# A change to a kernel

A Trainium2 kernel in raw Bass. Each change is traced through the code before it is run; then its result is given, and at the end why.

## The inputs

From the reference program:

~~~python
kernel_name = 'mk_adaln_d1_jaxref_r8_5ae1de'
~~~

The reference program's inputs, by name, type and shape:

~~~text
L0_attn_input_tensor: float32 [4, 1024, 128]
L0_attn_attention_mask: int32 [8, 512]
L0_attn_Wq: float32 [128, 128]
L0_attn_bq: float32 [128]
L0_attn_Wk: float32 [128, 128]
L0_attn_bk: float32 [128]
L0_attn_Wv: float32 [128, 128]
L0_attn_bv: float32 [128]
L0_attn_Wd: float32 [128, 128]
L0_attn_bd: float32 [128]
L0_attn_gamma: float32 [128]
L0_attn_beta: float32 [128]
L0_ffn_W_exp: float32 [128, 512]
L0_ffn_b_exp: float32 [512]
L0_ffn_up_weights: float32 [9, 256, 2, 2]
L0_ffn_up_bias: float32 [512]
L0_ffn_down_weights: float32 [9, 256, 2, 2]
L0_ffn_W_con: float32 [512, 128]
L0_ffn_b_con: float32 [128]
L0_ffn_down_bias: float32 [128]
L0_c: float32 [4, 128]
L0_wmod: float32 [128, 768]
~~~

## The kernel

This version passes the check below. Parts that the changes do not touch are left out, as marked.

~~~python
from contextlib import ExitStack
import concourse.bass as bass
from concourse import mybir
ALU = mybir.AluOpType
ACT = mybir.ActivationFunctionType
AX_X = mybir.AxisListType.X
AX_XY = mybir.AxisListType.XY
F32 = mybir.dt.float32
BF16 = mybir.dt.bfloat16
P = 128
TILES = 4
LN_EPS = 1e-5
ATTN_LN_EPS = 1e-12
ATTN_EPS = 1e-6
GATE_FLOOR = 0.25
def adaln_block_kernel(nc, x_in, Wq, bq, Wk, bk, Wv, bv, Wd, bd, gamma, beta, W_exp, b_exp, up_w, up_bias,
                       down_w, W_con, b_con, down_bias, c_in, wmod, out):
    B, S, D = x_in.shape
    HID = W_exp.shape[1]
    CH = HID // P
    NS = up_w.shape[0]
# ... lines 22 to 24 left out
    assert D == P and PER_B == 2 and CH == 4 and NS == 9 and GROUPS == 8
    SMALL = NS - 2
    x_v = x_in.rearrange("b (p j) d -> p b j d", p=P)
    out_v = out.rearrange("b (p j) d -> p b j d", p=P)
    with ExitStack() as ctx:
        def sb(name, shape, dt=F32):
            return ctx.enter_context(nc.sbuf_tensor(name, shape, dt))
        def sem(name):
            return ctx.enter_context(nc.semaphore(name))
        bank = [ctx.enter_context(nc.psum_tensor(f"bank{i}", [P, 512], F32)) for i in range(8)]
# ... lines 35 to 42 left out
        ident = sb("ident", [P, P])
# ... lines 44 to 46 left out
        bits = sb("bits", [P, SMALL])
        nbits = sb("nbits", [P, SMALL])
# ... lines 49 to 53 left out
        cols = sb("cols", [P, 7])
        bexp_s = sb("bexp_s", [P, CH])
# ... lines 56 to 67 left out
        gamma_rep = sb("gamma_rep", [P, D])
        beta_rep = sb("beta_rep", [P, D])
# ... lines 70 to 75 left out
        bsum = sb("bsum", [P, 1])
        scale_rep = sb("scale_rep", [P, B, D])
        shift_rep = sb("shift_rep", [P, B, D])
        ga_rep = sb("ga_rep", [P, B, D])
        ga_sign = sb("ga_sign", [P, B, D])
        ga_abs = sb("ga_abs", [P, B, D])
        gg_rep = sb("gg_rep", [P, B, D])
        gbeta_rep = sb("gbeta_rep", [P, B, D])
# ... lines 84 to 90 stand in the diff
        t_mat = sb("t_mat", [P, 2, CH, HID])
        wexp_s = sb("wexp_s", [P, HID])
        wexpT = sb("wexpT", [P, CH, D])
        wcon_s = sb("wcon_s", [P, CH, D])
        w_up = sb("w_up", [P, HID])
        w_down = sb("w_down", [P, CH, D])
        b_up = sb("b_up", [P, CH])
        bn1 = sb("bn1", [P, 2, TILES, 6])
# ... lines 99 to 103 left out
        gs = sb("gs", [P, B, D + 1])
        gT = sb("gT", [P, B, D])
        ks_row = sb("ks_row", [1, B, D])
        ks_eps = sb("ks_eps", [P, B])
        ks_diag = sb("ks_diag", [P, B, D])
# ... lines 109 to 128 left out
        reps_in = sem("reps_in")
# ... lines 130 to 132 left out
        raw_in = [sem(f"raw_in{i}") for i in range(2)]
# ... lines 134 to 137 left out
        bits_step = sem("bits_step")
# ... lines 139 to 154 left out
        mod_rep = sem("mod_rep")
        rep_copied = sem("rep_copied")
        ga_copied = sem("ga_copied")
        gate_step = sem("gate_step")
        gate_ready = sem("gate_ready")
        gate_b = sem("gate_b")
        bias_step = sem("bias_step")
        bias_ready = sem("bias_ready")
# ... lines 163 to 169 stand in the diff
        ln1_stats = sem("ln1_stats")
        ln1_pool = sem("ln1_pool")
        ln1_scale = sem("ln1_scale")
        n1a_ready = sem("n1a_ready")
        n1v_ready = sem("n1v_ready")
        r_half = sem("r_half")
        r_ready = sem("r_ready")
        n1T_ready = sem("n1T_ready")
# ... lines 178 to 183 left out
        g_saved = sem("g_saved")
        gT_mm = sem("gT_mm")
        gT_saved = sem("gT_saved")
        ks_mm = sem("ks_mm")
        ks_saved = sem("ks_saved")
        ks_eps_ready = sem("ks_eps_ready")
        ks_diag_ready = sem("ks_diag_ready")
        ksrep_mm = sem("ksrep_mm")
        ksrep_saved = sem("ksrep_saved")
# ... lines 193 to 195 left out
        m_saved = sem("m_saved")
        wexpT_mm = sem("wexpT_mm")
        wexpT_saved = sem("wexpT_saved")
        wup_mm = sem("wup_mm")
        wup_saved = sem("wup_saved")
        bup_mm = sem("bup_mm")
        bup_saved = sem("bup_saved")
        td_mm = sem("td_mm")
        td_saved = sem("td_saved")
# ... lines 205 to 233 left out
        def tiles(buf, g, w=D):
            return buf[:, bass.ds(g * TILES, TILES), 0:w]
        def used(eng, s, value):
            if not isinstance(value, int) or value > 0:
                eng.wait_ge(s, value)
        def apart(eng):
            eng.nop(nofuse=True)
        def bc(ap, shape):
            return ap.to_broadcast(shape)
        def per_tile(rep, b):
# ... lines 244 to 265 stand in the diff
                if t == NS - 1:
                    return t_mat[:, i, :, :].rearrange("p c n -> p (c n)")
                return prod[:, i, 4 * n - 8:8 * n - 8]
            for t in stages:
                if t == 0:
                    w = raw[:, i, 0:8].rearrange("p (k o i) -> p k i o", k=2, o=2)
                    for k in range(2):
                        ins = eng.tensor_copy(part(0).rearrange("p (k i o) -> p k i o", k=2, i=2)[:, k], w[:, k])
                    ins.then_inc(prod_step[i], 1)
                elif t == 1:
                    eng.wait_ge(prod_step[i], 1)
                    w = raw[:, i, 8:16].rearrange("p (l o i) -> p i o l", o=2, i=2)
                    for h in range(2):
                        ins = eng.tensor_tensor(
                            part(1).rearrange("p (h c o l) -> p h c o l", h=2, c=2, o=2)[:, h],
                            bc(part(0).rearrange("p (h c l) -> p h c l", h=2, c=2)[:, h].unsqueeze(2), [P, 2, 2, 2]),
                            bc(w[:, h].unsqueeze(1), [P, 2, 2, 2]), ALU.mult)
# ... lines 283 to 289 stand in the diff
                                      bc(fsel[:, i, 2 ** (t + 1):2 ** (t + 2)].rearrange("p (o l) -> p o l", o=2)
                                         .unsqueeze(1), [P, CH, 2, 2 ** t]),
                                      ALU.mult).then_inc(t_ready[i] if t == NS - 1 else prod_step[i], 1)
        block = ctx.enter_context(nc.Block())
        @block.sync
        def _(sp):
            sp.dma_start(x[:, 0:4, :], x_v[:, 0, 0:4, :]).then_inc(x_ld[0], 16)
            sp.dma_start(x[:, 4:8, :], x_v[:, 0, 4:8, :]).then_inc(x_ld[1], 16)
# ... lines 298 to 300 left out
            sp.dma_start(bd_rep[:, :], bass.AP(tensor=bd.tensor, offset=bd.offset, ap=[[0, P], [1, D]])).then_inc(bd_in, 16)
# ... lines 302 to 305 left out
            for i, w in enumerate((up_w, down_w)):
                sp.dma_start(raw[:, i, 0:16].rearrange("p (t n) -> p t n", t=2),
                             bass.AP(tensor=w.tensor, offset=w.offset,
                                     ap=[[8, P], [2 * HID, 2], [1, 8]])).then_inc(raw_in[i], 16)
                for t in range(2, NS):
                    at, n = region(t)
                    src = bass.AP(tensor=w.tensor, offset=w.offset + t * HID * 2,
                                  ap=[[n, 2 ** (8 - t)], [0, 2 ** (t - 1)], [1, n]])
                    sp.dma_start(raw[:, i, at:at + n], src).then_inc(raw_in[i], 16)
# ... lines 315 to 317 left out
            sp.dma_start(bexp_s[:, :], b_exp.rearrange("(p c) -> p c", c=CH)).then_inc(ffn_in, 16)
            for i, v in enumerate((b_con, down_bias)):
                sp.dma_start(fb_row[:, i:i + 1], v.rearrange("(d a) -> d a", a=1)).then_inc(ffn_in, 16)
            for dst, v in ((gamma_rep, gamma), (beta_rep, beta)):
                sp.dma_start(dst[:, :], bass.AP(tensor=v.tensor, offset=v.offset,
                                                ap=[[0, P], [1, D]])).then_inc(reps_in, 16)
            def store(b, k):
                g = 2 * b + k
                sp.wait_ge(out_ready, g + 1)
                sp.dma_start(out_v[:, bass.ds(b, 1), 4 * k:4 * k + 4, :].squeeze(1),
# ... lines 328 to 333 left out
        def _(pool):
            pool.memset(ident[:, :], 0.0).then_inc(id_zero, 1)
            pool.wait_ge(id_zero, 1)
            pool.affine_select(out=ident[:, :], in_=ident[:, :], compare_op=ALU.not_equal, fill=1.0, base=0,
# ... lines 338 to 345 left out
            def ln1(b):
                s = slice(8 * b, 8 * b + 8)
                pool.wait_ge(ln1_stats, 2 * b + 2)
                pool.tensor_tensor(ve1[:, s], mv1[:, s, 1], eps1[:, :], ALU.add).then_inc(ln1_pool, 1)
                pool.tensor_scalar(nm1[:, s], mv1[:, s, 0], -1.0, None, ALU.mult).then_inc(ln1_pool, 1)
# ... lines 351 to 353 left out
                pool.tensor_tensor(nb1[:, s], nm1[:, s], rs1[:, s], ALU.mult).then_inc(ln1_scale, 1)
# ... lines 355 to 366 left out
            def step_a(b, k):
                g = 2 * b + k
                pool.wait_ge(n1a_ready, g + 1)
                pool.wait_ge(n1v_ready, g + 1)
                apart(pool)
                pool.tensor_tensor(tiles(r, g), n1[:, k, :, :], per_tile(scale_rep, b), ALU.mult).then_inc(r_half, 1)
                pool.wait_ge(r_half, g + 1)
                apart(pool)
                pool.tensor_tensor(tiles(r, g), tiles(r, g), per_tile(shift_rep, b), ALU.add).then_inc(r_ready, 1)
            step_a(0, 0)
            step_a(0, 1)
            ln1(2)
            step_a(1, 0)
            step_a(1, 1)
            ln1(3)
# ... lines 382 to 395 stand in the diff
                apart(pool)
                pool.tensor_tensor(qk[:, :, :], tiles(q, g), per_tile(ks_rep, b), ALU.mult).then_inc(qks_ready, 1)
            def step_b(b, k, attn=True, prev=True, more=True):
                g = 2 * b + k
                if prev:
                    bp = b - 1 + k
                    pool.wait_ge(nh_ready, g)
                    apart(pool)
                    pool.tensor_tensor(nh[:, 1 - k, :, :], nh[:, 1 - k, :, :], per_tile(gg_rep, bp),
                                       ALU.mult).then_inc(nhg_ready, 1)
                if more:
                    if k == 0:
                        divisor(b, 1)
                    else:
                        divisor(b + 1, 0)
                if attn:
                    pool.tensor_tensor(tiles(x, g), tiles(x, g), per_tile(gbeta_rep, b), ALU.add).then_inc(xb_ready, 1)
                lo, hi = (0 if attn else 4), (8 if prev else 4)
                if attn:
                    pool.wait_ge(ln2_stats, g + 1)
                if prev:
                    pool.wait_ge(ln3_stats, g)
                    used(pool, n3_ready, g - 1)
                used(pool, nh_ready, g - 1)
                pool.tensor_tensor(ve[:, lo:hi], mv[:, k, lo:hi, 1], eps23[:, lo:hi], ALU.add).then_inc(ln_pool, 1)
                pool.tensor_scalar(nm[:, lo:hi], mv[:, k, lo:hi, 0], -1.0, None, ALU.mult).then_inc(ln_pool, 1)
                pool.wait_ge(ln_pool, 3 * g + 2)
                pool.tensor_tensor(rs[:, k, lo:hi], ve[:, lo:hi], power[:, lo:hi], ALU.pow).then_inc(ln_pool, 1)
                pool.wait_ge(ln_pool, 3 * g + 3)
# ... lines 425 to 430 stand in the diff
                step_b(b, 0)
                step_b(b, 1)
            step_b(B - 1, 0)
            step_b(B - 1, 1, more=False)
            step_b(B, 0, attn=False, more=False)
        @block.scalar
        def _(sc_e):
            sc_e.dma_start(c4[:, :], c_in).then_inc(c_ld, 16)
# ... lines 439 to 445 left out
            sc_e.copy(wT[:, :, :], bank[1][:, :].rearrange("p (a b) -> p a b", a=4)).then_inc(wT_copied, 1)
            def norm1(b, k):
# ... lines 448 to 451 left out
                apart(sc_e)
                for t in range(2):
                    s = g * TILES + t
                    ins = sc_e.activation(n1[:, k, t, :], x[:, bass.ds(s, 1), :].squeeze(1), ACT.Identity,
                                          bias=nb1[:, bass.ds(s, 1)], scale=rs1[:, bass.ds(s, 1)])
                ins.then_inc(n1a_ready, 1)
            def shift_scale(b, k):
# ... lines 459 to 461 left out
                apart(sc_e)
                sc_e.activation(hT[:, k, :], bank[k][:, :], ACT.Identity, bias=modc[:, 0, bass.ds(b, 1)],
                                scale=modc[:, 1, bass.ds(b, 1)]).then_inc(hT_ready, 1)
# ... lines 465 to 474 left out
            def step_a(b, k, norm=True):
                g = 2 * b + k
                shift_scale(b, k)
                if norm:
                    norm1(b + 1, k)
                if not isinstance(b, int) or g > 0:
                    exps(b - 1 + k, 1 - k)
# ... lines 482 to 484 left out
            step_a(0, 0)
            sc_e.wait_ge(gates_mm, 2)
            for b in range(B):
                ins = sc_e.copy(ga_rep[:, b, :], bank[6 + b // 2][:, b % 2 * D:b % 2 * D + D])
                ins.then_inc(ga_copied, 1)
            sc_e.nop().then_inc(g_saved, 1)
            step_a(0, 1)
            with sc_e.Fori(1, B - 1) as b:
# ... lines 493 to 501 stand in the diff
                sc_e.wait_ge(td_mm, ic + 1)
                sc_e.copy(t_down[:, ic, :].rearrange("q (p c) -> q c p", c=CH),
                          bank[7 - ic % 2][:, :].rearrange("q (c p) -> q c p", c=CH)).then_inc(td_saved, 1)
            sc_e.wait_ge(gT_mm, 1)
# ... lines 506 to 513 stand in the diff
                g = 2 * b + k
                sc_e.wait_ge(qnT_mm, g + 1)
                used(sc_e, attn_mm, g - 1)
                sc_e.copy(qT[:, k, :], bank[0][:, :]).then_inc(qT_ready, 1)
            def norm2(b, k):
                g = 2 * b + k
                sc_e.wait_ge(ln_scale, g + 1)
                used(sc_e, x1_ready, g - 1)
                for t in range(TILES):
# ... lines 523 to 525 left out
            def ffn_in_T(b, k):
# ... lines 527 to 529 left out
                apart(sc_e)
                sc_e.activation(h3T[:, k, :], bank[2][:, :], ACT.Identity, bias=modc[:, 3, bass.ds(b, 1)],
                                scale=modc[:, 4, bass.ds(b, 1)]).then_inc(h3T_ready, 1)
            def gelu(b, k, c):
# ... lines 534 to 537 left out
                sc_e.activation(act[:, k, c, :], bank[3 + c % 3][:, :], ACT.Gelu,
                                bias=b_up[:, c:c + 1]).then_inc(gelu_done, 1)
            def gate_y(b, k):
# ... lines 541 to 543 left out
                apart(sc_e)
                sc_e.activation(yT[:, k, :], bank[6][:, :], ACT.Identity, bias=gbc[:, 1, bass.ds(b, 1)],
                                scale=gbc[:, 0, bass.ds(b, 1)]).then_inc(yT_ready, 1)
            def step_b(b, k, attn=True, ffn=True, last=True):
                if ffn:
                    ffn_in_T(b - 1, k)
                if attn:
                    attn_T(b, k)
                if last:
                    gate_y(b - 2 + k, 1 - k)
                if ffn:
                    for c in range(CH - 1):
                        gelu(b - 1, k, c)
                if attn:
                    norm2(b, k)
                if ffn:
                    gelu(b - 1, k, CH - 1)
            attn_T(0, 0)
# ... lines 562 to 570 stand in the diff
            step_b(1, 1)
            with sc_e.Fori(2, B) as b:
                step_b(b, 0)
                step_b(b, 1)
            step_b(B, 0, attn=False)
            step_b(B, 1, attn=False)
            gate_y(B - 1, 1)
        @block.vector
        def _(dve):
# ... lines 580 to 590 left out
            for t in range(SMALL):
                v = ident[:, :].rearrange("p (a i l) -> p a i l", i=2, l=2 ** t)[:, :, 1, :]
                ins = dve.reduce_sum(bits[:, t:t + 1], v, AX_XY)
            ins.then_inc(bits_step, 1)
            dve.wait_ge(bits_step, 1)
            dve.tensor_scalar(nbits[:, :], bits[:, :], -1.0, 1.0, ALU.mult, ALU.add).then_inc(bits_step, 1)
            stats1(0)
            dve.wait_ge(silu_exp, 1)
            dve.tensor_scalar(sig[:, 1, :], sig[:, 0, :], 1.0, None, ALU.add).then_inc(silu_step, 1)
# ... lines 600 to 602 left out
            dve.tensor_tensor(sc[:, :], bank[0][:, 0:B], sig[:, 2, :], ALU.mult).then_inc(sc_ready, 1)
# ... lines 604 to 609 left out
            for j in (1, 4):
                ins = dve.tensor_scalar(modc[:, j, :], modc[:, j, :], 1.0, None, ALU.add)
            ins.then_inc(modc_ready, 1)
            dve.wait_ge(cols_ready, 1)
            dve.tensor_copy(cols[:, :], bank[3][:, 0:7]).then_inc(cols_copied, 1)
            dve.wait_ge(cols_copied, 1)
            dve.tensor_scalar(bias_1[:, :], cols[:, 0:2], 1.0, None, ALU.add).then_inc(bias_step, 1)
# ... lines 617 to 626 left out
            def norm1(b, k):
# ... lines 628 to 631 left out
                apart(dve)
                for t in range(2, TILES):
                    s = g * TILES + t
                    ins = dve.tensor_scalar(n1[:, k, t, :], x[:, bass.ds(s, 1), :].squeeze(1),
                                            rs1[:, bass.ds(s, 1)], nb1[:, bass.ds(s, 1)], ALU.mult, ALU.add)
# ... lines 637 to 643 left out
            dve.wait_ge(vb_mm, 1)
            dve.wait_ge(bv_in, 16)
            dve.tensor_tensor(vb_row[:, :], bv_row[:, :], bank[2][0:1, 0:D], ALU.subtract).then_inc(vb_ready, 1)
            dve.wait_ge(bd_in, 16)
            for b in range(B):
                dve.wait_ge(mod_rep, b // 2 + 1)
                m = bank[6 + b // 2][:, b % 2 * 2 * D:][:, 0:2 * D]
                dve.tensor_scalar(scale_rep[:, b, :], m[:, D:2 * D], 1.0, None, ALU.add).then_inc(rep_copied, 1)
# ... lines 652 to 657 stand in the diff
                for h in range(2):
                    dve.wait_ge(exp_ready, 2 * g + h + 1)
                    em = e[:, h, :].rearrange("p (t w d) -> p t w d", t=2, w=2)
                    pv = bank[2 + 2 * k + h][:, :].rearrange("p (t w d) -> p t w d", t=2, w=2)
                    dve.tensor_tensor(kf[:, k, 2 * h:2 * h + 2, :], em[:, :, 1, :], pv[:, :, 1, :], ALU.max)
                    dve.tensor_tensor(q[:, bass.ds(TILES * g + 2 * h, 2), :], em[:, :, 0, :], pv[:, :, 0, :],
                                      ALU.max).then_inc(phi_ready, 1)
            def save_g(b):
                dve.wait_ge(sums_done, 2 * b + 4)
                dve.tensor_copy(gs[:, bass.ds(b, 1), :].squeeze(1), bank[6][:, 0:D + 1]).then_inc(g_saved, 1)
            def step_a(b, k, norm=True):
                g = 2 * b + k
                if norm:
                    norm1(b + 1, k)
                if not isinstance(b, int) or g > 0:
                    phi(b - 1 + k, 1 - k)
            step_a(0, 0)
# ... lines 675 to 687 stand in the diff
                                     op0=ALU.mult, op1=ALU.max).then_inc(gate_step, 1)
            dve.wait_ge(gate_step, 2)
            dve.tensor_scalar(ga_abs[:, :, :], ga_abs[:, :, :], GATE_FLOOR, None, ALU.max).then_inc(gate_step, 1)
# ... lines 691 to 698 stand in the diff
            dve.scalar_tensor_tensor(out=gbw[:, 1, :], in0=modc[:, 5, :], scalar=-1.0, in1=modc[:, 5, :],
                                     op0=ALU.mult, op1=ALU.max).then_inc(gate_b, 1)
            dve.wait_ge(gate_b, 3)
            dve.tensor_scalar(gbw[:, 2, :], gbw[:, 1, :], GATE_FLOOR, None, ALU.max).then_inc(gate_b, 1)
            dve.wait_ge(gate_b, 4)
            dve.scalar_tensor_tensor(out=gbc[:, 0, :], in0=gbw[:, 0, :], scalar=-1.0, in1=gbw[:, 2, :],
# ... lines 705 to 721 stand in the diff
                              bc(head_mask[:, :].unsqueeze(1), [P, B, P]), ALU.mult).then_inc(kv_saved, 1)
            def divide(b, k):
                g = 2 * b + k
                dve.wait_ge(qks_ready, g + 1)
                used(dve, z_ready, g)
                dve.reduce_sum(den[:, :], qk[:, :, :].rearrange("p t (h e) -> p (t h) e", e=HD), AX_X).then_inc(den_ready, 1)
                dve.wait_ge(den_ready, g + 1)
                used(dve, qn_ready, g)
# ... lines 730 to 732 left out
                dve.tensor_tensor(qn[:, k, :, :].rearrange("p t (h e) -> p (t h) e", e=HD),
                                  tiles(q, g).rearrange("p t (h e) -> p (t h) e", e=HD),
                                  bc(z[:, :].unsqueeze(2), [P, TILES * HEADS, HD]), ALU.mult).then_inc(qn_ready, 1)
            def step_b(b, k, attn=True, prev=True, more=True, norm=True, final=True):
                g = 2 * b + k
                if prev:
                    dve.wait_ge(nhg_ready, g)
                    dve.wait_ge(xb_ready, g)
                    dve.tensor_tensor(tiles(x, g - 1), nh[:, 1 - k, :, :], tiles(x, g - 1), ALU.add).then_inc(x1_ready, 1)
                    dve.wait_ge(x1_ready, g)
                    used(dve, ln3_stats, g - 1)
                    for t in range(TILES):
                        ins = dve.bn_stats(bn3[:, t, :], x[:, bass.ds(TILES * (g - 1) + t, 1), :].squeeze(1))
                    ins.then_inc(bn3_done, 1)
                    dve.wait_ge(bn3_done, g)
                    for t in range(TILES):
                        ins = dve.bn_aggr(mv[:, k, 4 + t, :], bn3[:, t, :])
                    ins.then_inc(ln3_stats, 1)
                if attn:
                    dve.wait_ge(attn_mm, g + 1)
                    dve.wait_ge(r_ready, g + 1)
                    used(dve, nh_ready, g - 1)
                    dve.tensor_tensor(hs[:, k, :, :], bank[1][:, :].rearrange("p (t d) -> p t d", t=TILES),
                                      tiles(r, g), ALU.add).then_inc(hs_ready, 1)
                    dve.wait_ge(hs_ready, g + 1)
                    used(dve, ln2_stats, g)
                    for t in range(TILES):
                        ins = dve.bn_stats(bn2[:, t, :], hs[:, k, t, :])
                    ins.then_inc(bn2_done, 1)
                    dve.wait_ge(bn2_done, g + 1)
                    for t in range(TILES):
                        ins = dve.bn_aggr(mv[:, k, t, :], bn2[:, t, :])
                    ins.then_inc(ln2_stats, 1)
                if more:
                    if k == 0:
                        divide(b, 1)
                    else:
                        divide(b + 1, 0)
                if final:
                    dve.wait_ge(y_mm, g - 2)
                    dve.tensor_tensor(tiles(x, g - 3), bank[7][:, :].rearrange("p (t d) -> p t d", t=TILES),
                                      tiles(x, g - 3), ALU.add).then_inc(out_ready, 1)
                if norm:
                    dve.wait_ge(ln_scale, g + 1)
                    used(dve, n3T_mm, g - 2)
                    for t in range(TILES):
# ... lines 779 to 789 stand in the diff
                step_b(b, 0)
                step_b(b, 1)
            step_b(B - 1, 0)
            step_b(B - 1, 1, more=False)
            step_b(B, 0, attn=False, more=False)
            step_b(B, 1, attn=False, prev=False, more=False, norm=False)
            step_b(B + 1, 0, attn=False, prev=False, more=False, norm=False)
        @block.tensor
        def _(pe):
            pe.wait_ge(id_ready, 1)
            pe.wait_ge(c_ld, 16)
            pe.transpose(bank[0][:, 0:B], c4[:, :], ident[0:B, 0:B]).then_inc(cT_ready, 1)
# ... lines 802 to 815 left out
            pe.transpose(bank[3][:, 0:7], rows[:, :], ident[0:7, 0:7]).then_inc(cols_ready, 1)
            pe.wait_ge(w_in, 64)
            for i in range(4):
                ins = pe.transpose(bank[1][:, i * P:(i + 1) * P], w_raw[:, i, :], ident[:, :])
            ins.then_inc(wT_ready, 1)
            def transposes1(b, k):
# ... lines 822 to 825 left out
                for t in range(TILES):
                    ins = pe.transpose(bank[k][:, t * P:(t + 1) * P], n1[:, k, t, :], ident[:, :])
# ... lines 828 to 839 left out
            def sums(b, k):
# ... lines 841 to 843 left out
                if k == 0:
                    pe.wait_ge(g_saved, b + 1)
                for t in range(TILES):
                    ins = pe.matmul(bank[6][:, 0:D + 1], kf[:, k, t, :], r[:, bass.ds(TILES * g + t, 1), :].squeeze(1),
                                    start=(k == 0 and t == 0), stop=(k == 1 and t == TILES - 1))
                ins.then_inc(sums_done, 1)
            def step_a(b, k):
                g = 2 * b + k
                transposes1(b + k, 1 - k)
                qk_product(b, k)
                if not isinstance(b, int) or b > 0:
                    sums(b - 1, k)
            transposes1(0, 0)
            pe.wait_ge(bias_step, 5)
            for w in range(2):
                ins = pe.transpose(bank[4][0:3, w * D:(w + 1) * D], bias_p[:, w, :], ident[:, :])
# ... lines 860 to 862 left out
            pe.matmul(bank[2][0:1, 0:D], cols[:, 2:3], wT[:, 2, :], start=True, stop=True).then_inc(vb_mm, 1)
# ... lines 864 to 875 left out
            step_a(0, 1)
            with pe.Fori(1, B - 1) as b:
                step_a(b, 0)
                step_a(b, 1)
            step_a(B - 1, 0)
            pe.wait_ge(ffn_in, 80)
            pe.wait_ge(ga_copied, B)
            for c in range(CH):
                ins = pe.transpose(bank[7][:, c * P:(c + 1) * P],
                                   wexp_s[:, :].rearrange("d (p c) -> d c p", c=CH)[:, c], ident[:, :])
            ins.then_inc(wexpT_mm, 1)
            qk_product(B - 1, 1)
            sums(B - 2, 1)
            sums(B - 1, 0)
# ... lines 890 to 896 stand in the diff
                    ins = pe.transpose(bank[7 - ic % 2][:, c * P:(c + 1) * P], t_mat[:, 1, c, ic * P:(ic + 1) * P],
                                       ident[:, :])
                ins.then_inc(td_mm, 1)
            pe.wait_ge(g_saved, B + 1)
            pe.wait_ge(phi_ready, 2 * GROUPS)
            for b in range(B):
                ins = pe.transpose(bank[2][:, b * P:(b + 1) * P], gs[:, b, 0:D], ident[:, :])
            ins.then_inc(gT_mm, 1)
            for b in range(B):
                ins = pe.matmul(bank[3][0:1, b * P:(b + 1) * P], gs[:, b, D:D + 1], ident[:, :], start=True, stop=True)
# ... lines 907 to 928 stand in the diff
            ins.then_inc(m_mm, 1)
            def q_transposes(b, k):
                g = 2 * b + k
                pe.wait_ge(qn_ready, g + 1)
                used(pe, qT_ready, g)
                for t in range(TILES):
                    ins = pe.transpose(bank[0][:, t * P:(t + 1) * P], qn[:, k, t, :], ident[:, :])
                ins.then_inc(qnT_mm, 1)
            def attention(b, k):
                g = 2 * b + k
                pe.wait_ge(qT_ready, g + 1)
                used(pe, hs_ready, g)
                for t in range(TILES):
                    ins = pe.matmul(bank[1][:, t * P:(t + 1) * P], qT[:, k, t * P:(t + 1) * P],
                                    m_mat[:, bass.ds(b, 1), :].squeeze(1), start=True, stop=True)
                ins.then_inc(attn_mm, 1)
            def transposes3(b, k):
# ... lines 946 to 948 left out
                for t in range(TILES):
                    ins = pe.transpose(bank[2][:, t * P:(t + 1) * P], n3[:, k, t, :], ident[:, :])
                ins.then_inc(n3T_mm, 1)
            def up(b, k, c):
# ... lines 953 to 956 left out
                pe.matmul(bank[3 + c % 3][:, :], w_up[:, c * P:(c + 1) * P], h3T[:, k, :],
# ... lines 958 to 966 left out
            def y_transposes(b, k):
# ... lines 968 to 970 left out
                for t in range(TILES):
                    ins = pe.transpose(bank[7][:, t * P:(t + 1) * P], yT[:, k, t * P:(t + 1) * P], ident[:, :])
                ins.then_inc(y_mm, 1)
            def step_b(b, k, attn=True, ffn=True, last=True):
                if attn:
                    q_transposes(b, k)
                if ffn:
                    transposes3(b - 1, k)
                if last:
                    down(b - 2 + k, 1 - k, 2)
                    down(b - 2 + k, 1 - k, 3)
                if attn:
                    attention(b, k)
                if ffn:
                    up(b - 1, k, 0)
                    up(b - 1, k, 1)
                if last:
                    y_transposes(b - 2 + k, 1 - k)
                if ffn:
                    up(b - 1, k, 2)
# ... lines 991 to 1010 stand in the diff
            with pe.Fori(2, B) as b:
                step_b(b, 0)
                step_b(b, 1)
            step_b(B, 0, attn=False)
            step_b(B, 1, attn=False)
            down(B - 1, 1, 2)
            down(B - 1, 1, 3)
            y_transposes(B - 1, 1)
# ... lines 1019 to 1041 left out
~~~

## The check

Each version is built for the chip and then run in the instruction-level simulator with its race detector on. The run must end, and the outputs must be finite and agree with the reference within bounds. A version can fail by a data race, a semaphore race, a deadlock, NaN or inf, wrong values, a read of memory that it has not written, or a refusal by the build. The simulator fills memory that was never written with NaN and refuses most reads of bytes that still belong to an earlier tile.

## Change 1, to the kernel above

~~~diff
--- before.py
+++ after.py
@@ -84,7 +84,7 @@
         act = sb("act", [P, 2, CH, TILES * P])
         raw = act[:, :, :, :].rearrange("p i c n -> p i (c n)")
         prod = sb("prod", [P, 2, 2048])
-        t_down = prod[:, 0, :].rearrange("p (c n) -> p c n", c=CH)
+        t_down = act[:, 1, :, :]
         h3T = prod[:, 1, 0:1024].rearrange("p (k n) -> p k n", k=2)
         yT = prod[:, 1, 1024:2048].rearrange("p (k n) -> p k n", k=2)
         fsel = sb("fsel", [P, 2, 1024])
@@ -163,7 +163,7 @@
         vb_mm = sem("vb_mm")
         vb_ready = sem("vb_ready")
         gates_mm = sem("gates_mm")
-        fsel_step = [sem(f"fsel_step{i}") for i in range(2)]
+        fsel_step = sem("fsel_step")
         prod_step = [sem(f"prod_step{i}") for i in range(2)]
         t_ready = [sem(f"t_ready{i}") for i in range(2)]
         bn1_done = sem("bn1_done")
@@ -244,22 +244,6 @@
             return bc(rep[:, bass.ds(b, 1), :], [P, TILES, D])
         def region(t):
             return (8 * t, 8) if t < 2 else (4 * 2 ** t, 4 * 2 ** t)
-        def select(eng, i):
-            def weights(t, bit):
-                at, n = region(t)
-                return raw[:, i, at:at + n].rearrange("p (l o i) -> p i o l", o=2, i=2)[:, bit]
-            def out(buf, t):
-                return buf[:, i, 2 ** (t + 1):2 ** (t + 2)].rearrange("p (o l) -> p o l", o=2)
-            eng.wait_ge(raw_in[i], 16 * (NS - 1))
-            eng.wait_ge(bits_step, 2)
-            other = t_mat[:, :, :, :].rearrange("p i c n -> p i (c n)")
-            for t in range(2, NS):
-                eng.tensor_scalar(out(fsel, t), weights(t, 0), nbits[:, t - 2:t - 1], None, ALU.mult)
-                ins = eng.tensor_scalar(out(other, t), weights(t, 1), bits[:, t - 2:t - 1], None, ALU.mult)
-            ins.then_inc(fsel_step[i], 1)
-            eng.wait_ge(fsel_step[i], 1)
-            eng.tensor_tensor(fsel[:, i, 8:1024], fsel[:, i, 8:1024], other[:, i, 8:1024],
-                              ALU.add).then_inc(fsel_step[i], 1)
         def products(eng, i, stages):
             def part(t):
                 n = 2 ** (t + 1)
@@ -283,7 +267,7 @@
                     ins.then_inc(prod_step[i], 1)
                 else:
                     if t == 2:
-                        eng.wait_ge(fsel_step[i], 2)
+                        eng.wait_ge(fsel_step, 2 * i + 2)
                     eng.wait_ge(prod_step[i], t)
                     eng.tensor_tensor(part(t).rearrange("p (c o l) -> p c o l", c=CH, o=2),
                                       bc(part(t - 1).rearrange("p (c l) -> p c l", c=CH).unsqueeze(2), [P, CH, 2, 2 ** t]),
@@ -382,14 +366,8 @@
             with pool.Fori(2, B) as b:
                 step_a(b, 0)
                 step_a(b, 1)
-            select(pool, 1)
+            pool.wait_ge(raw_in[1], 16 * (NS - 1))
             products(pool, 1, range(NS))
-            pool.wait_ge(gate_ready, 1)
-            pool.wait_ge(reps_in, 32)
-            for b in range(B):
-                pool.tensor_tensor(gg_rep[:, b, :], ga_rep[:, b, :], gamma_rep[:, :], ALU.mult).then_inc(gate_step, 1)
-                pool.tensor_tensor(gbeta_rep[:, b, :], ga_rep[:, b, :], beta_rep[:, :], ALU.mult).then_inc(gate_step, 1)
-            pool.wait_ge(gate_step, 3 + 2 * B)
             def divisor(b, k):
                 g = 2 * b + k
                 used(pool, den_ready, g)
@@ -425,6 +403,12 @@
                 pool.tensor_tensor(nb[:, k, lo:hi], nm[:, lo:hi], rs[:, k, lo:hi], ALU.mult).then_inc(ln_scale, 1)
             pool.wait_ge(ksrep_saved, 1)
             divisor(0, 0)
+            pool.wait_ge(gate_ready, 1)
+            pool.wait_ge(reps_in, 32)
+            for b in range(B):
+                pool.tensor_tensor(gg_rep[:, b, :], ga_rep[:, b, :], gamma_rep[:, :], ALU.mult).then_inc(gate_step, 1)
+                pool.tensor_tensor(gbeta_rep[:, b, :], ga_rep[:, b, :], beta_rep[:, :], ALU.mult).then_inc(gate_step, 1)
+            pool.wait_ge(gate_step, 3 + 2 * B)
             step_b(0, 0, prev=False)
             step_b(0, 1)
             with pool.Fori(1, B - 1) as b:
@@ -493,9 +477,9 @@
                 step_a(b, 0)
                 step_a(b, 1)
             step_a(B - 1, 0, norm=False)
+            step_a(B - 1, 1, norm=False)
             sc_e.wait_ge(wexpT_mm, 1)
             sc_e.copy(wexpT[:, :, :], bank[7][:, :].rearrange("p (a b) -> p a b", a=CH)).then_inc(wexpT_saved, 1)
-            step_a(B - 1, 1, norm=False)
             exps(B - 1, 1)
             sc_e.preload_act_table(ACT.Gelu)
             def save_t_down(ic):
@@ -506,8 +490,6 @@
             sc_e.copy(gT[:, :, :], bank[2][:, :].rearrange("p (a b) -> p a b", a=B)).then_inc(gT_saved, 1)
             sc_e.wait_ge(ksrep_mm, 1)
             sc_e.copy(ks_rep[:, :, :], bank[4][:, :].rearrange("p (a b) -> p a b", a=B)).then_inc(ksrep_saved, 1)
-            sc_e.wait_ge(wup_mm, 1)
-            sc_e.copy(w_up[:, :], bank[7][:, :]).then_inc(wup_saved, 1)
             sc_e.wait_ge(m_mm, 1)
             sc_e.copy(m_mat[:, :, :], bank[2][:, :].rearrange("p (a b) -> p a b", a=B)).then_inc(m_saved, 1)
             def attn_T(b, k):
@@ -562,9 +544,11 @@
             for ic in range(CH):
                 save_t_down(ic)
             norm2(0, 0)
+            sc_e.wait_ge(wup_mm, 1)
+            sc_e.copy(w_up[:, :], bank[4][:, :]).then_inc(wup_saved, 1)
+            step_b(0, 1, ffn=False, last=False)
             sc_e.wait_ge(wdown_mm, 1)
             sc_e.copy(w_down[:, :, :], bank[3][:, :].rearrange("p (a b) -> p a b", a=CH)).then_inc(wdown_saved, 1)
-            step_b(0, 1, ffn=False, last=False)
             sc_e.wait_ge(bup_saved, 1)
             sc_e.wait_ge(gate_b, 6)
             step_b(1, 0, last=False)
@@ -652,6 +636,22 @@
                 dve.tensor_tensor(shift_rep[:, b, :], m[:, 0:D], bd_rep[:, :], ALU.add).then_inc(rep_copied, 1)
             stats1(4)
             stats1(5)
+            def weights(i, t, bit):
+                at, n = region(t)
+                return raw[:, bass.ds(i, 1), at:at + n].squeeze(1).rearrange("p (l o i) -> p i o l", o=2, i=2)[:, bit]
+            def chosen(i, t):
+                return fsel[:, bass.ds(i, 1), 2 ** (t + 1):2 ** (t + 2)].squeeze(1).rearrange("p (o l) -> p o l", o=2)
+            def select_clear(i):
+                for t in range(2, NS):
+                    ins = dve.tensor_scalar(chosen(i, t), weights(i, t, 0), nbits[:, t - 2:t - 1], None, ALU.mult)
+                ins.then_inc(fsel_step, 1)
+            def select_set(i):
+                dve.wait_ge(fsel_step, 2 * i + 1)
+                apart(dve)
+                for t in range(2, NS):
+                    ins = dve.scalar_tensor_tensor(out=chosen(i, t), in0=weights(i, t, 1), scalar=bits[:, t - 2:t - 1],
+                                                   in1=chosen(i, t), op0=ALU.mult, op1=ALU.add)
+                ins.then_inc(fsel_step, 1)
             def phi(b, k):
                 g = 2 * b + k
                 dve.wait_ge(sums_done, g + 1)
@@ -675,13 +675,27 @@
             stats1(6)
             stats1(7)
             step_a(0, 1)
-            select(dve, 0)
+            for i in range(2):
+                dve.wait_ge(raw_in[i], 16 * (NS - 1))
             with dve.Fori(1, B - 1) as b:
                 step_a(b, 0)
+                select_clear(b - 1)
                 step_a(b, 1)
+                select_set(b - 1)
                 save_g(b - 1)
             step_a(B - 1, 0, norm=False)
-            products(dve, 0, range(NS - 1))
+            products(dve, 0, range(NS - 2))
+            step_a(B - 1, 1, norm=False)
+            save_g(B - 2)
+            products(dve, 0, (NS - 2,))
+            phi(B - 1, 1)
+            save_g(B - 1)
+            dve.wait_ge(g_saved, B + 1)
+            dve.tensor_scalar(ks_eps[:, :], gs[:, :, D], ATTN_EPS, None, ALU.add).then_inc(ks_eps_ready, 1)
+            dve.wait_ge(ks_eps_ready, 1)
+            for b in range(B):
+                ins = dve.tensor_scalar(ks_diag[:, b, :], ident[:, :], ks_eps[:, b:b + 1], None, ALU.mult)
+            ins.then_inc(ks_diag_ready, 1)
             dve.wait_ge(ga_copied, B)
             dve.tensor_scalar(ga_sign[:, :, :], ga_rep[:, :, :], 0.0, 2.0, ALU.is_ge, ALU.mult).then_inc(gate_step, 1)
             dve.scalar_tensor_tensor(out=ga_abs[:, :, :], in0=ga_rep[:, :, :], scalar=-1.0, in1=ga_rep[:, :, :],
@@ -691,8 +705,8 @@
             dve.wait_ge(gate_step, 3)
             dve.scalar_tensor_tensor(out=ga_rep[:, :, :], in0=ga_sign[:, :, :], scalar=-1.0, in1=ga_abs[:, :, :],
                                      op0=ALU.add, op1=ALU.mult).then_inc(gate_ready, 1)
-            step_a(B - 1, 1, norm=False)
-            save_g(B - 2)
+            dve.wait_ge(ks_mm, 1)
+            dve.tensor_copy(ks_row[:, :, :], bank[3][0:1, :].rearrange("p (a b) -> p a b", a=B)).then_inc(ks_saved, 1)
             dve.wait_ge(ffn_in, 80)
             dve.tensor_tensor(bsum[:, :], fb_row[:, 0:1], fb_row[:, 1:2], ALU.add).then_inc(gate_b, 1)
             dve.tensor_scalar(gbw[:, 0, :], modc[:, 5, :], 0.0, 2.0, ALU.is_ge, ALU.mult).then_inc(gate_b, 1)
@@ -705,17 +719,6 @@
                                      op0=ALU.add, op1=ALU.mult).then_inc(gate_b, 1)
             dve.wait_ge(gate_b, 5)
             dve.tensor_scalar(gbc[:, 1, :], gbc[:, 0, :], bsum[:, 0:1], None, ALU.mult).then_inc(gate_b, 1)
-            phi(B - 1, 1)
-            products(dve, 0, (NS - 1,))
-            save_g(B - 1)
-            dve.wait_ge(g_saved, B + 1)
-            dve.tensor_scalar(ks_eps[:, :], gs[:, :, D], ATTN_EPS, None, ALU.add).then_inc(ks_eps_ready, 1)
-            dve.wait_ge(ks_eps_ready, 1)
-            for b in range(B):
-                ins = dve.tensor_scalar(ks_diag[:, b, :], ident[:, :], ks_eps[:, b:b + 1], None, ALU.mult)
-            ins.then_inc(ks_diag_ready, 1)
-            dve.wait_ge(ks_mm, 1)
-            dve.tensor_copy(ks_row[:, :, :], bank[3][0:1, :].rearrange("p (a b) -> p a b", a=B)).then_inc(ks_saved, 1)
             dve.wait_ge(kv_mm, 1)
             dve.wait_ge(mask_step, 3)
             dve.tensor_tensor(kvT[:, :, :], bank[5][:, :].rearrange("p (a b) -> p a b", a=B),
@@ -779,11 +782,12 @@
                         ins = dve.tensor_scalar(n3[:, 1 - k, t, :], x[:, bass.ds(TILES * (g - 1) + t, 1), :].squeeze(1),
                                                 rs[:, k, 4 + t:5 + t], nb[:, k, 4 + t:5 + t], ALU.mult, ALU.add)
                     ins.then_inc(n3_ready, 1)
-            dve.wait_ge(bup_mm, 1)
-            dve.tensor_tensor(b_up[:, :], bank[0][:, 0:CH], cols[:, 3:7], ALU.add).then_inc(bup_saved, 1)
             divide(0, 0)
+            products(dve, 0, (NS - 1,))
             step_b(0, 0, prev=False, norm=False, final=False)
             step_b(0, 1, final=False)
+            dve.wait_ge(bup_mm, 1)
+            dve.tensor_tensor(b_up[:, :], bank[5][:, 0:CH], cols[:, 3:7], ALU.add).then_inc(bup_saved, 1)
             step_b(1, 0, final=False)
             step_b(1, 1)
             with dve.Fori(2, B - 1) as b:
@@ -890,7 +894,7 @@
             sums(B - 1, 1)
             def t_down_transposes(ic):
                 if ic < 2:
-                    pe.wait_ge(wup_saved, 1)
+                    pe.wait_ge(wexpT_saved, 1)
                 else:
                     pe.wait_ge(td_saved, ic - 1)
                 for c in range(CH):
@@ -907,22 +911,12 @@
             ins.then_inc(ks_mm, 1)
             pe.wait_ge(ks_diag_ready, 1)
             pe.matmul(bank[4][:, :], ones[:, :], ks_diag[:, :, :], start=True, stop=True).then_inc(ksrep_mm, 1)
-            pe.wait_ge(wexpT_saved, 1)
-            pe.wait_ge(t_ready[0], 1)
-            for c in range(CH):
-                ins = pe.matmul(bank[7][:, :], wexpT[:, c, :], t_mat[:, 0, c, :], start=(c == 0), stop=(c == CH - 1))
-            ins.then_inc(wup_mm, 1)
             pe.wait_ge(gT_saved, 1)
             pe.wait_ge(ks_saved, 1)
             for b in range(B):
                 pe.matmul(bank[5][:, b * P:(b + 1) * P], wT[:, 2, :], gT[:, b, :], start=True, stop=False)
                 ins = pe.matmul(bank[5][:, b * P:(b + 1) * P], vb_row[:, :], ks_row[:, b, :], start=False, stop=True)
             ins.then_inc(kv_mm, 1)
-            for ic in range(CH):
-                for c in range(CH):
-                    ins = pe.matmul(bank[0][:, ic:ic + 1], t_mat[:, 0, c, ic * P:(ic + 1) * P], bexp_s[:, c:c + 1],
-                                    start=(c == 0), stop=(c == CH - 1))
-            ins.then_inc(bup_mm, 1)
             pe.wait_ge(kv_saved, 1)
             for b in range(B):
                 ins = pe.matmul(bank[2][:, b * P:(b + 1) * P], kvT[:, b, :], wT[:, 3, :], start=True, stop=True)
@@ -991,20 +985,34 @@
                     down(b - 1, k, 0)
                     up(b - 1, k, 3)
                     down(b - 1, k, 1)
-            pe.wait_ge(bup_saved, 1)
             q_transposes(0, 0)
             pe.wait_ge(t_ready[1], 1)
+            t_down_transposes(0)
+            t_down_transposes(1)
+            pe.wait_ge(m_saved, 1)
+            attention(0, 0)
+            t_down_transposes(2)
+            t_down_transposes(3)
+            pe.wait_ge(t_ready[0], 1)
+            pe.wait_ge(ksrep_saved, 1)
+            for c in range(CH):
+                ins = pe.matmul(bank[4][:, :], wexpT[:, c, :], t_mat[:, 0, c, :], start=(c == 0), stop=(c == CH - 1))
+            ins.then_inc(wup_mm, 1)
+            q_transposes(0, 1)
             for ic in range(CH):
-                t_down_transposes(ic)
+                for c in range(CH):
+                    ins = pe.matmul(bank[5][:, ic:ic + 1], t_mat[:, 0, c, ic * P:(ic + 1) * P], bexp_s[:, c:c + 1],
+                                    start=(c == 0), stop=(c == CH - 1))
+            ins.then_inc(bup_mm, 1)
+            attention(0, 1)
             pe.wait_ge(td_saved, CH)
             for c in range(CH):
                 for ic in range(CH):
                     ins = pe.matmul(bank[3][:, c * P:(c + 1) * P], t_down[:, ic, c * P:(c + 1) * P], wcon_s[:, ic, :],
                                     start=(ic == 0), stop=(ic == CH - 1))
             ins.then_inc(wdown_mm, 1)
-            pe.wait_ge(m_saved, 1)
-            attention(0, 0)
-            step_b(0, 1, ffn=False, last=False)
+            pe.wait_ge(wup_saved, 1)
+            pe.wait_ge(bup_saved, 1)
             pe.wait_ge(wdown_saved, 1)
             step_b(1, 0, last=False)
             step_b(1, 1)
~~~

### Trace

1. The hunks, in order.
 - `t_down` moves from `prod[:, 0]` to `act[:, 1]`, which is also `raw[:, 1]`.
 - `fsel_step` becomes one semaphore.
 - `select` is removed, with its waits on `raw_in` and `bits_step` and its scratch in `t_mat`.
 - `products` waits `2 * i + 2`.
 - Pool: waits `raw_in[1]` itself, and the `gg_rep`/`gbeta_rep` block moves after `divisor(0, 0)`.
 - ACT: the `wexpT` copy moves after `step_a(B - 1, 1)`; the `w_up` copy reads bank 4 after `norm2(0, 0)`; `step_b(0, 1)` precedes the `w_down` copy.
 - DVE: `select_clear`/`select_set` enter the loop; products, gates and ks work are reordered; `b_up` reads bank 5 after `step_b(0, 1)`.
 - PE: the first two t_down transposes wait `wexpT_saved`; wup goes to bank 4, bup to bank 5, and both move later.

2. Sizes. `GROUPS == 8` and `PER_B == 2` give B = 4. `raw` has 4*512 = 2048 columns per i. `region(8)` is 1024..2048, so it fits. For t, the weights slice has 4*2^t elements, and bit selection leaves [P, 2, 2^t]. `chosen` is 2^(t+1)..2^(t+2), also [P, 2, 2^t]. For t = 2..8 it covers 8..1024, which is exactly what `products` reads. The arithmetic w0*nbits + w1*bits is unchanged. Both tensor inputs of `scalar_tensor_tensor` are in SBUF from partition 0, so the quadrant rule for two SBUF inputs in the Trainium skill's VectorE page is met.

3. `fsel_step` by hand. The loop takes b = 1, 2, so i = 0, 1. Clear(0) makes it 1; set(0) waits 1 and makes it 2; clear(1) makes 3; set(1) waits 3 and makes 4. DVE products wait 2 and Pool products wait 4. DVE alone increments, so no other increment can meet a wait. The pair read at value 2 is `fsel[:, 0]`, which i = 1 never touches.

4. Is `nbits` read before it lands, now that `wait_ge(bits_step, 2)` is gone? The reader is now DVE, the writer's engine. The skill's VectorE page warns that program order alone does not make a same-engine read-after-write safe. After the nbits write, DVE issues `tensor_copy(cols...)` with `then_inc(cols_copied, 1)` and runs `dve.wait_ge(cols_copied, 1)`. VectorE is a strict FIFO, so that later completion covers nbits and bits, long before the loop. Closed.

5. `raw` arrivals: 1 + 7 DMAs of 16 make 128 = 16 * (NS - 1). DVE waits both before its loop; Pool waits `raw_in[1]` before stage 0. Closed.

6. Product chain for i = 0: `range(7)` runs stages 0..6 and brings `prod_step[0]` to 7. Stage 7 waits 7 and makes 8. Stage 8 waits 8, writes `t_mat[:, 0]` and raises `t_ready[0]`. `prod[:, 0]` still holds part(7), because `t_down` no longer lives there. Stage 8 now runs after `divide(0, 0)`, and nothing has overwritten its inputs.

7. Does the ACT write of `t_down` race readers of `raw[:, 1]`? DVE's reads end at `fsel_step` 4, Pool waits for it and later raises `t_ready[1]`. PE waits `t_ready[1]` before the transposes, and ACT waits `td_mm`. Pool's own stage 0 and 1 reads are behind its `prod_step[1]` waits. Next, `gelu` overwrites `act[:, 1]` in `step_b(1, 1)`; ACT has by then waited `wdown_mm`, after PE's reads of `t_down`. For `act[:, 0]`, the reads of `raw[:, 0]` end before `t_ready[0]`, then `wup_mm`, which ACT waits. Ordered both ways.

8. Banks.
 - Bank 7: wexpT is read by ACT and raises `wexpT_saved`; t_down(0) waits for it.
 - Bank 6: t_down(1) follows PE's `wait_ge(g_saved, B + 1)`, reached only after the last `save_g` (1 + 4).
 - t_down(2) waits `td_saved` 1 and t_down(3) waits 2, each the reader of its bank.
 - Bank 4: wup follows `ksrep_saved`.
 - Bank 5: bup follows `kv_saved`.
 - Bank 3: wdown follows `ks_saved`.
 - Bank 0: it no longer holds bup, so the removed `bup_saved` wait before `q_transposes(0, 0)` guards nothing.
 - Before `step_b(1, 0)` PE waits `wup_saved`, `bup_saved`, `wdown_saved`, covering banks 4, 5 and 3 for `up`; `td_saved` 4 covers 6 and 7.

9. Accumulation bits: bup groups open one after another in bank 5, each finished before the next `start`. The clear touches bits and not data, as the skill's PSUM page states, so finished columns keep their sums.

10. Deadlock, first part. ACT's `step_a(3, 1)` needs group 7's transposes and group 6's qk product, which PE issues before the wexpT transposes. PE's `qk_product(3, 1)` does not wait on wexpT. DVE then does phi(3,0), save_g(2), stage 7, phi(3,1), save_g(3). `save_g(3)` waits `sums_done` 10 and PE's last sums needs phi(3,1). The relative order of phi and save_g is the old one. ks_eps, ks_diag, gates and ks_row follow; PE's `ks_mm` needs none of the gates.

11. Deadlock, second part. Pool: products(1), then `ksrep_saved`, divisor(0,0). PE: kv, m, `q_transposes(0, 0)` (divide(0,0)), t_ready[1], t_down 0 and 1, attention(0,0), t_down 2 and 3, t_ready[0], wup. ACT: attn_T(0,0), four saves, norm2(0,0), wup copy, attn_T(0,1). DVE's stage 8 comes before its `attn_mm` wait and needs no PE work. norm2(0,0) needs Pool's `ln_scale`, which needs DVE's step_b(0,0), which needs attention(0,0), already issued. PE's `q_transposes(0, 1)` needs divide(0,1), inside DVE's step_b(0,0). attention(0,1) needs attn_T(0,1), after `wup_mm`. DVE's step_b(0,1) needs attention(0,1) and Pool's nhg, which needs norm2(0,0). Then `bup_mm` is already up. ACT's `wdown_mm` needs `td_saved` 4. No cycle.

12. Gate counters: DVE makes `gate_step` 3 before `gate_ready`; Pool adds 8 and waits 11. `gg_rep` and `gbeta_rep` are first read in Pool's step_b, after that wait. `ga_rep` keeps its `ga_copied` wait.

13. Left out: parts of the bodies of `down`, `up` and `exps`, and the tail of the kernel. Whether the extra dynamic offsets in the DVE loop (about four per t) exhaust registers is not shown by any printed line.

14. Weighing: the riskiest new access is ACT's write of `t_down` over `raw[:, 1]`, closed by `pe.wait_ge(t_ready[1], 1)` on one side and ACT's `wait_ge(wdown_mm, 1)` on the other. The dropped `bits_step` wait closes through `cols_copied`. A pass is the forecast.

Verdict before the run: it passes the check (chance of passing: 83 in 100).

### Result

The version passed the check.

## Why change 1 passed

A near version failed with a data race:

~~~text
RaceCondition: Single-core race (core 0)
WRITE(prod) without proper synchronization with prior op READ(prod) which is DVE instruction #208, but this WRITE is only synchronized with DVE instructions through #207.
Prior Instruction I-1552 : DVE TensorTensor wait:S[prod_step0]>=8 out=[dt.float32@t_mat_set:[[4096, 128], [1, 2048]]] in=[dt.float32@prod_set+1016:[[4096, 128], [256, 4], [0, 2], [1, 256]], dt.float32@fsel_set+512:[[2048, 128], [0, 4], [1, 512]]] op=AluOpType.mult  update:S[t_ready0]++1
Current Instruction I-745 : ACT TensorCopy wait:S[td_mm]>=2 out=[dt.float32@prod_set+512:[[4096, 128], [1, 4], [4, 128]]] in=[dt.float32@bank6_set:[[512, 128], [1, 512]]]  update:S[td_saved]++1
~~~

From that version to this one:

~~~diff
--- before.py
+++ after.py
@@ -85,5 +85,5 @@
         raw = act[:, :, :, :].rearrange("p i c n -> p i (c n)")
         prod = sb("prod", [P, 2, 2048])
-        t_down = prod[:, 0, :].rearrange("p (c n) -> p c n", c=CH)
+        t_down = act[:, 1, :, :]
         h3T = prod[:, 1, 0:1024].rearrange("p (k n) -> p k n", k=2)
         yT = prod[:, 1, 1024:2048].rearrange("p (k n) -> p k n", k=2)
~~~

The riskiest point is where `t_down` lives. Stage 8 of `products(dve, 0, (NS - 1,))` now runs after `divide(0, 0)` and reads part(7), columns 1016 to 2039 of `prod[:, 0]`. PE's first t_down transposes wait only for `t_ready[1]`, `wexpT_saved` and earlier work. The old kernel waited `t_ready[0]` for wup and then `wup_saved`, which kept stage 8 ahead of the copies.

The near version kept `t_down` in `prod[:, 0]`. Its ACT copy for ic = 1 (`td_mm` >= 2, `prod_set+512`) writes columns 512 to 1023. These meet DVE #208's read in 1016 to 1023, while the copy is ordered only through #207, likely the end of `divide(0, 0)`.

`t_down = act[:, 1, :, :]` removes the overlap. The new home is `raw[:, 1]`. DVE's reads there end with `fsel_step` 4, which Pool awaits. Pool's own reads are in stages 0 and 1, and its chain ends in `t_ready[1]`, awaited by PE before `td_mm`. ACT waits `wdown_mm` before gelu writes `act[:, 1]` again.

The deciding rule is the message's: a write must be synchronized with the prior read of the same bytes. The rest comes from the code.

On a chip. No chip run of this version is shown, and a pass in the simulator leaves that open.

The trace in hindsight. The forecast was right. Steps 6 and 7 decided it: stage 8's inputs are no longer overwritten, and the new buffer is ordered on both sides. The pass settles, for the simulator, the missing `bits_step` wait of step 4 and the deadlock traces of steps 10 and 11. It also settles step 13's doubt about dynamic offsets and registers, since the build accepted them. Step 13 left `down`, `up`, `exps` and the kernel's tail unread.

To carry over. When a product stage is moved later and the wait on its result moves with it, check every buffer that aliases the stage's inputs. For the buffer's new home, trace the last old reader to the first write, and the last new reader to the next overwrite.
